# A change to a kernel

A Trainium2 kernel in raw Bass. Each change is traced through the code before it is run; then its result is given, and at the end why.

## The inputs

From the reference program:

~~~python
kernel_name = 'mk_xattn_ffn_d2_seqx_r4_ba8db4'
~~~

The reference program's inputs, by name, type and shape:

~~~text
x: float32 [4, 512, 512]
ctx_2048: float32 [4, 512, 512]
mask_Bx1xS2_ff0: float32 [4, 1, 512]
L0_ffn_Wsh_up: float32 [2, 512, 256]
L0_ffn_Wsh_down: float32 [2, 256, 512]
L0_ffn_Wrt_up: float32 [16, 512, 256]
L0_ffn_Wrt_down: float32 [16, 256, 512]
L0_ffn_W_router: float32 [512, 16]
L1_xattn_Wq: float32 [512, 2048]
L1_xattn_Wk: float32 [512, 2048]
L1_xattn_Wv: float32 [512, 2048]
L1_xattn_Wo: float32 [2048, 512]
L1_ffn_W1: float32 [2048, 512]
L1_ffn_W2: float32 [512, 2048]
L1_ffn_W3: float32 [2048, 512]
~~~

## The kernel

This version passes the check below. Parts that the changes do not touch are left out, as marked.

~~~python
from contextlib import ExitStack
import concourse.bass as bass
from concourse import mybir
F32 = mybir.dt.float32
F32R = mybir.dt.float32r
BF16 = mybir.dt.bfloat16
U32 = mybir.dt.uint32
I32 = mybir.dt.int32
ALU = mybir.AluOpType
ACT = mybir.ActivationFunctionType
AX = mybir.AxisListType
P = 128
B, S, D = 4, 512, 512
KD = D // P
TB = S // P
NT = B * TB
# ... lines 17 to 21 left out
ROUND_MAGIC = 1.5 * 2.0 ** 20
EXPONENT_BITS = 0x7F800000
E_SH, E_RT, DE = 2, 16, 256
E_ALL = E_SH + E_RT
# ... lines 26 to 32 stand in the diff
GH = 256
KG = GH // P
NG = FH // GH
def three_pass(pe, out, w_hi, w_lo, x_hi, x_lo, k_tiles):
    for k in range(k_tiles):
        for j, (w, x) in enumerate(((w_hi, x_hi), (w_hi, x_lo), (w_lo, x_hi))):
            ins = pe.matmul(out, w(k), x(k), start=(k == 0 and j == 0), stop=(k == k_tiles - 1 and j == 2))
    return ins
def f32(ap):
# ... lines 42 to 54 stand in the diff
        self.x_res = x_res
        self.raw = sb("row_stats", [NT, 6])
        self.mean_var = sb("mean_var", [NT, 2])
        self.rstd = sb("rstd", [NT])
# ... lines 59 to 61 left out
        self.chain = ctx.enter_context(nc.semaphore("row_stats_chain"))
# ... lines 63 to 67 left out
    def read(self, dve, g):
        for j in range(TB * g, TB * (g + 1)):
            ins = dve.bn_stats(self.raw[:, j, :], self.x_res[:, j, :])
# ... lines 71 to 91 left out
class RawWeights:
    def __init__(self, nc, ctx, shapes, slices):
        self.slices = slices
        self.raw = {n: ctx.enter_context(nc.sbuf_tensor(f"w{n}_raw", [P] + shape, F32)) for n, shape in shapes.items()}
        self.loaded = {n: ctx.enter_context(nc.semaphore(f"w{n}_in")) for n in shapes}
    def load(self, sp, n, index):
        src = self.slices[n]
        sp.dma_start(self.raw[n][:], src[index] if isinstance(index, int) else src[bass.ds(index, 1)]
                     ).then_inc(self.loaded[n], 16)
class LayerNorm:
    def __init__(self, al, stats, ident, banks, later_banks=None, keep=False):
        self.stats, self.ident, self.banks, self.later_banks = stats, ident, banks, later_banks or banks
        self.keep = keep
        self.xn = al.sb("ln_xn", [NT if keep else TB, D])
# ... lines 106 to 114 left out
    def vector_norm(self, dve, g, nth):
        if nth > 0 and not self.keep:
            dve.wait_ge(self.turned, TB * nth)
        for j in range(TB):
            i = TB * g + j
            dve.tensor_scalar(self.xn[:, self.row(nth, j), :], self.stats.x_res[:, i, :], self.stats.mean_var[:, i, 0:1],
                              self.stats.rstd[:, i:i + 1], ALU.subtract, ALU.mult).then_inc(self.xn_ready, 1)
    def tensor_turn(self, pe, nth, tiles=range(TB), bank_free=None, banks_free=None):
        if banks_free:
            banks_free()
        for j in tiles:
# ... lines 126 to 132 left out
            for k in range(KD):
                ins = pe.transpose(self.bank(nth, j)[:, k * P:(k + 1) * P], self.xn[:, self.row(nth, j), k * P:(k + 1) * P],
                                   self.ident[:, :])
            ins.then_inc(self.turned, 1)
    def scalar_hi(self, act, nth, xT_hi, slot, tiles=range(TB)):
        for j in tiles:
            act.wait_ge(self.turned, TB * nth + j + 1)
            c = (TB * slot + j) * P
            act.activation(xT_hi[:, :, c:c + P], self.bank(nth, j)[:, :].rearrange("p (k t) -> p k t", k=KD),
                           ACT.Copy).then_inc(self.hi_ready, 1)
# ... lines 143 to 148 left out
def batch_product_phase(nc, x, ctx_in, bias, consts, x_res, ident, had, stats):
    with ExitStack() as ctx:
        al = Alloc(nc, ctx, "a")
        raw = al.sb("ctx_raw", [NT, D])
        xn = al.sb("xn", [NT, D])
        scaled = al.sb("scaled", [2, TB, D])
# ... lines 155 to 198 left out
        def _(sp):
            for g in range(B):
                sp.dma_start(x_res[:, TB * g:TB * g + TB, :], tiles(x, g)).then_inc(x_in[g], 16)
            for g in range(B):
                sp.dma_start(raw[:, TB * g:TB * g + TB, :], tiles(ctx_in, g)).then_inc(c_in[g], 16)
            sp.dma_start(ident[:, :], consts[0]).then_inc(const_in, 16)
            sp.dma_start(had_raw[:, :], consts[1]).then_inc(const_in, 16)
            for b in range(B):
                sp.dma_start(bias_bc[:, b, :], bias[b].partition_broadcast(P)).then_inc(bias_in, 16)
        @block.gpsimd
        def _(pool):
# ... lines 210 to 219 left out
            nc.gpsimd.partition_all_reduce(amax_all[:, :], amax[:, :], P,
                                           bass.bass_isa.ReduceOp.max).then_inc(amax_over, 1)
# ... lines 222 to 232 left out
        def _(act):
# ... lines 234 to 244 left out
            act.activation(ident_bf[:, :], ident[:, :], ACT.Copy).then_inc(const_ready, 1)
            act.activation(had[:, :], had_raw[:, :], ACT.Copy).then_inc(const_ready, 1)
# ... lines 247 to 254 left out
            for b in range(B):
# ... lines 256 to 260 left out
                for t in range(TB):
                    act.wait_ge(turned, TB * b + t + 1)
                    act.activation(xqT[:, :, t * P:(t + 1) * P], turn[t].rearrange("p (k t) -> p k t", k=KD),
                                   ACT.Copy).then_inc(turned_out, 1)
        @block.vector
        def _(dve):
# ... lines 267 to 274 left out
            for g in range(B):
                dve.wait_ge(x_in[g], 16)
                stats.read(dve, g)
            stats.finish(dve, 0, B)
            dve.tensor_scalar(neg_mean[:, :], stats.mean_var[:, :, 0], -1.0, None, ALU.mult).then_inc(neg_mean_ready, 1)
            for i in range(TB * (B - 1), TB * B):
                ins = dve.tensor_scalar(xn[:, i, :], x_res[:, i, :], stats.mean_var[:, i, 0:1],
                                        stats.rstd[:, i:i + 1], ALU.subtract, ALU.mult)
# ... lines 283 to 312 left out
            def add(b):
                dve.wait_ge(biased, BIAS_ORDER.index(b) + 1)
                for t in range(TB):
                    i = TB * b + t
                    dve.wait_ge(product, i + 1)
                    dve.scalar_tensor_tensor(out=x_res[:, i, :], in0=banks[t][:, :], scalar=unscale[:, 1:2],
                                             in1=x_res[:, i, :], op0=ALU.mult, op1=ALU.add).then_inc(added, 1)
            lift(0)
            for n in range(1, 2 * B):
                lift(n)
                clip(n - 1)
                if n >= 4 and n % 2 == 0:
                    add(n // 2 - 2)
                    dve.wait_ge(added, TB * (n // 2 - 1))
                    stats.read(dve, n // 2 - 2)
            add(B - 2)
            dve.wait_ge(added, TB * (B - 1))
            stats.read(dve, B - 2)
            clip(2 * B - 1)
            stats.finish(dve, 0, B - 1)
            add(B - 1)
        @block.tensor
        def _(pe):
            pe.wait_ge(const_ready, 2)
            for b in range(B):
# ... lines 338 to 346 left out
                for t in range(TB):
                    if b > 0:
                        pe.wait_ge(added, TB * (b - 1) + t + 1)
                    for k in range(KD):
# ... lines 351 to 356 stand in the diff
    with ExitStack() as ctx:
        al = Alloc(nc, ctx, "e")
        up_raw = al.sb("up_raw", [2, KD, DE])
        up_hi = al.sb("up_hi", [2, KD, DE], F32R)
        up_lo = al.sb("up_lo", [2, KD, DE], F32R)
        down_raw = al.sb("down_raw", [2, KE, D])
        down_hi = al.sb("down_hi", [2, KE, D], F32R)
        down_lo = al.sb("down_lo", [2, KE, D], F32R)
# ... lines 365 to 389 left out
        tile_no = al.sb("tile_no", [NSLOT])
        passed = al.sb("passed", [NSLOT, E_RT])
        tile_f = al.sb("tile_f", [NSLOT])
        tile_expert = al.sb("tile_expert", [NSLOT], I32)
        logitsT = al.sb("logitsT", [S])
        xg = al.sb("xg", [XG_RING, D])
# ... lines 396 to 399 left out
        ln = LayerNorm(al, stats, ident, down_bank, keep=True)
# ... lines 401 to 406 left out
        dense = ExitStack()
        ald = Alloc(nc, dense, "e")
        xT_hi = ald.sb("xT_hi", [KD, 2 * S], F32R)
        xT_lo = ald.sb("xT_lo", [KD, 2 * S], F32R)
# ... lines 411 to 423 stand in the diff
        up_hi_ready = al.sem("up_hi_ready")
        up_ready = al.sem("up_ready")
        down_hi_ready = al.sem("down_hi_ready")
        down_ready = al.sem("down_ready")
# ... lines 428 to 439 left out
        cleared = al.sem("cleared")
# ... lines 441 to 445 left out
        up_done = al.sem("up_done")
# ... lines 447 to 449 left out
        down_done = al.sem("down_done")
        added = al.sem("added")
        xg_in = [al.sem(f"xg_in{i}") for i in range(XG_RING)]
# ... lines 453 to 460 left out
        y_stored = [al.sem(f"y_stored{i}") for i in range(Y_RING)]
        y_back = [al.sem(f"y_back{b}") for b in range(B)]
        combined = al.sem("combined")
        block = ctx.enter_context(nc.Block())
        rows = lambda a: a.rearrange("(k p) n -> p k n", p=P)
        UNITS = B * E_SH
        turned_over = lambda t: t[:, :].rearrange("p (k t) -> p k t", t=P)
        @block.sync
        def _(sp):
            sp.dma_start(router_raw[:, :, :], rows(W_router)).then_inc(router_in, 16)
            for i in range(E_SH):
                sp.dma_start(up_raw[:, i], rows(Wsh_up[i])).then_inc(up_in[i], 16)
                sp.dma_start(down_raw[:, i], rows(Wsh_down[i])).then_inc(down_in[i], 16)
            sp.wait_ge(zeros_ready, 2)
            sp.dma_start(xg_dram.rearrange("(t p) d -> p t d", p=P),
                         xg[:, 0:1, :].to_broadcast([P, NSLOT, D])).then_inc(cleared, 16)
            for name in "qkvo":
                head_weights.load(sp, name, 0)
# ... lines 479 to 490 stand in the diff
                    sp.wait_ge(scattered, 16 * 2 * NT)
                sp.dma_start(xg[:, i % XG_RING, :], xg_dram[i * P:(i + 1) * P, :]).then_inc(xg_in[i % XG_RING], 16)
            def store(i):
                sp.wait_ge(y_ready, i + 1)
                sp.dma_start(y_dram[i * P:(i + 1) * P, :], y_out[:, i % Y_RING, :]).then_inc(y_stored[i % Y_RING], 16)
# ... lines 496 to 504 stand in the diff
        def _(pool):
            pool.memset(zeros[:, :], 0.0).then_inc(zeros_ready, 1)
            pool.memset(xg[:, 0, :], 0.0).then_inc(zeros_ready, 1)
            pool.wait_ge(zeros_ready, 1)
            pool.wait_ge(router_in, 16)
            pool.tensor_copy(router_hi[:, :, :], router_raw[:, :, :]).then_inc(router_hi_ready, 1)
            pool.wait_ge(router_hi_ready, 1)
# ... lines 512 to 520 stand in the diff
                pool.tensor_tensor(up_hi[:, i], up_raw[:, i], zero.to_broadcast([P, KD, DE]),
                                   ALU.add).then_inc(up_hi_ready, 1)
                pool.wait_ge(up_hi_ready, i + 1)
                pool.tensor_tensor(up_lo[:, i], up_raw[:, i], f32(up_hi[:, i]), ALU.subtract).then_inc(up_ready, 1)
# ... lines 525 to 531 stand in the diff
            pool.memset(chosen[:, NT, :], 0.0).then_inc(const_ready, 1)
            for i in range(2):
                pool.memset(run[i][:, 0:8], 0.0).then_inc(const_ready, 1)
            pool.iota(tile_no[:, :], [[1, NSLOT]], base=0, channel_multiplier=0,
# ... lines 536 to 539 left out
            def butterfly_load(c):
                if c > 0:
                    pool.wait_ge(w2_out, 16 * c)
                pool.dma_start(w2a[:, :], W2[c * P:(c + 1) * P, :]).then_inc(w2_in, 16)
# ... lines 544 to 553 left out
            def butterfly_store(c):
                pool.wait_ge(w2_step, 8 * (c + 1))
                pool.dma_start(W2_scratch[c * P:(c + 1) * P, :], w2a[:, :]).then_inc(w2_out, 16)
# ... lines 557 to 563 left out
            for i in range(2):
                pool.wait_ge(slots_ready, i + 1)
                for j in range(NT):
                    pool.indirect_dma_start(
# ... lines 568 to 574 stand in the diff
                    butterfly_store(2)
                if n == 17:
                    butterfly_load(3)
                if n % 4 == 3 and 20 <= n < 36:
# ... lines 579 to 581 left out
            for i in range(Y_RING):
                pool.wait_ge(y_stored[i], 16 * len(range(i, NSLOT, Y_RING)))
            for b in range(B):
                if b >= 2:
                    pool.wait_ge(combined, 2 * TB * (b - 1))
                for i in range(2):
                    for t in range(TB):
                        pool.indirect_dma_start(
                            y_in[:, 2 * TB * (b % 2) + TB * i + t, :], None, y_dram[:, :],
                            bass.IndirectOffsetOnAxis(ap=slot[i][:, TB * b + t:TB * b + t + 1], axis=0),
                            bounds_check=NSLOT * P - 1, oob_is_err=False).then_inc(y_back[b], 16)
        @block.scalar
        def _(act):
            def unit(s):
                for k in range(KE):
                    act.wait_ge(up_done, s * KE + k + 1)
                    u_bank = up_bank[s % 2][k]
                    act.activation(u_bank[:, :], u_bank[:, :], ACT.Gelu).then_inc(gelu_ready, 1)
                    act.wait_ge(gelu_ready, s * KE + k + 1)
                    if s >= 2 and k == 0:
                        act.wait_ge(down_done, (s - 1) * TB)
                    act.activation(mid_hi[:, s % 2, k], u_bank[:, :], ACT.Copy).then_inc(mid_hi_ready, 1)
            def logitsT_out(b):
                act.wait_ge(routed, b + 1)
                act.activation(logitsT[0:E_RT, :], logitsT_bank, ACT.Copy).then_inc(logitsT_ready, 1)
            def logits_out(b):
                act.wait_ge(logits_turned, b + 1)
                act.activation(logits[:, TB * b:TB * (b + 1), :], logits_bank, ACT.Copy).then_inc(logits_ready, 1)
            def turned_hi(b):
                if b >= 2:
                    act.wait_ge(up_done, (2 * b - 2) * KE)
# ... lines 613 to 629 left out
            logits_out(3)
            act.wait_ge(shifted, 1)
            act.activation(probs[:, :, :], probs[:, :, :], ACT.Exp).then_inc(exp_ready, 1)
            unit(5)
# ... lines 634 to 646 stand in the diff
                    act.wait_ge(up_done, UNITS * KE)
                if n >= 2:
                    act.wait_ge(g_up_done, n - 1)
                act.activation(xgT_hi[:, n % 2], turned_over(xgT_bank[n % 2]), ACT.Copy).then_inc(xgT_hi_ready, 1)
            def gelu(n):
                act.wait_ge(g_up_done, n + 1)
                if n == 0:
                    act.wait_ge(down_done, UNITS * TB)
                if n >= 2:
                    act.wait_ge(gmid_turned, n - 1)
                act.activation(gmid[:, n % 2, :], mid_bank[n % 2][:, 0:DE], ACT.Gelu).then_inc(gmid_ready, 1)
            def mid_turn_hi(n):
# ... lines 659 to 661 left out
                act.activation(midT_hi[:, n % 2], turned_over(midT_bank[n % 2])[:, 0:KE],
                               ACT.Copy).then_inc(midT_hi_ready, 1)
            def out(n):
                act.wait_ge(g_down_done, n + 1)
                if n >= Y_RING:
                    act.wait_ge(y_stored[n % Y_RING], 16 * (n // Y_RING))
                act.activation(y_out[:, n % Y_RING, :], y_bank[n % 2][:, :], ACT.Copy).then_inc(y_ready, 1)
# ... lines 669 to 673 left out
            for n in range(NSLOT):
                mid_turn_hi(n)
                if n + 2 < NSLOT:
                    turn_hi(n + 2)
                    split_up(n + 2)
                if n + 1 < NSLOT:
# ... lines 680 to 682 left out
        def _(dve):
# ... lines 684 to 690 left out
            def low(s):
                for k in range(KE):
                    dve.wait_ge(mid_hi_ready, s * KE + k + 1)
                    dve.tensor_tensor(mid_lo[:, s % 2, k], up_bank[s % 2][k][:, :], f32(mid_hi[:, s % 2, k]),
                                      ALU.subtract).then_inc(mid_ready, 1)
            def add(s):
                for t in range(TB):
                    n = s * TB + t
                    dve.wait_ge(down_done, n + 1)
                    x_tile = x_res[:, TB * (s // 2) + t, :]
# ... lines 701 to 722 left out
            def assign():
# ... lines 724 to 740 left out
                link(dve.tensor_tensor(passed[0:1], tile_no[0:1, :].unsqueeze(2).to_broadcast([1, NSLOT, E_RT]),
                                       run[0][0:1, 8:].unsqueeze(1).to_broadcast([1, NSLOT, E_RT]), ALU.is_ge))
# ... lines 743 to 748 left out
            stats.compute(dve, B - 1)
# ... lines 750 to 767 left out
            low(6)
            assign()
            add(5)
            low(7)
            add(6)
# ... lines 773 to 788 stand in the diff
                                  ALU.subtract).then_inc(xgT_ready, 1)
            def mid_turn_lo(n):
                dve.wait_ge(midT_hi_ready, n + 1)
                dve.tensor_tensor(midT_lo[:, n % 2], turned_over(midT_bank[n % 2])[:, 0:KE], f32(midT_hi[:, n % 2]),
                                  ALU.subtract).then_inc(midT_ready, 1)
            split_up(0)
            turn_lo(0)
            split_down(0)
# ... lines 797 to 805 stand in the diff
            for b in range(B):
                dve.wait_ge(y_back[b], 16 * 2 * TB)
                for i in range(2):
                    if i == 1:
                        dve.wait_ge(combined, 2 * TB * b + TB)
                    for t in range(TB):
                        j = TB * b + t
                        dve.scalar_tensor_tensor(out=x_res[:, j, :], in0=y_in[:, 2 * TB * (b % 2) + TB * i + t, :],
                                                 scalar=gate[i][:, j:j + 1], in1=x_res[:, j, :], op0=ALU.mult,
                                                 op1=ALU.add).then_inc(combined, 1)
                if b < 2:
                    dve.wait_ge(combined, 2 * TB * (b + 1))
                    stats.compute(dve, b)
        @block.tensor
        def _(pe):
# ... lines 821 to 829 left out
            def turn_logits(b):
                pe.wait_ge(logitsT_ready, b + 1)
                for t in range(TB):
                    ins = pe.transpose(logits_bank[:, t, :], logitsT[0:E_RT, t * P:(t + 1) * P],
                                       ident[0:E_RT, 0:E_RT])
                ins.then_inc(logits_turned, 1)
            def up(s):
                b, e = s // 2, s % 2
                cols = slice((b % 2) * S, (b % 2 + 1) * S)
                if b == 0:
                    pe.wait_ge(up_ready, e + 1)
                pe.wait_ge(ln.lo_ready, TB * (b + 1))
                for k in range(KE):
                    if s >= 2:
                        pe.wait_ge(mid_ready, (s - 2) * KE + k + 1)
                    ks = slice(k * P, (k + 1) * P)
                    three_pass(pe, up_bank[s % 2][k][:, :], lambda c: up_hi[:, e, c, ks], lambda c: up_lo[:, e, c, ks],
                               lambda c: xT_hi[:, c, cols], lambda c: xT_lo[:, c, cols], KD).then_inc(up_done, 1)
            def down(s):
                e = s % 2
                if s < 2:
                    pe.wait_ge(down_ready, e + 1)
                pe.wait_ge(mid_ready, (s + 1) * KE)
                for t in range(TB):
# ... lines 854 to 857 left out
                    three_pass(pe, down_bank[n % 3][:, :], lambda k: mid_hi[:, s % 2, k, ts],
                               lambda k: mid_lo[:, s % 2, k, ts], lambda k: down_hi[:, e, k, :],
                               lambda k: down_lo[:, e, k, :], KE).then_inc(down_done, 1)
# ... lines 861 to 899 left out
            def turn(n):
                pe.wait_ge(xg_in[n % XG_RING], 16 * (n // XG_RING + 1))
                if n < 2:
                    pe.wait_ge(mid_ready, (UNITS - 1) * KE)
                else:
                    pe.wait_ge(xgT_ready, n - 1)
                for k in range(KD):
                    ins = pe.transpose(xgT_bank[n % 2][:, k * P:(k + 1) * P], xg[:, n % XG_RING, k * P:(k + 1) * P],
                                       ident[:, :])
                ins.then_inc(xg_turned, 1)
            def g_up(n):
                pe.wait_ge(up_ready, E_SH + n + 1)
                pe.wait_ge(xgT_ready, n + 1)
                if n < 2:
                    pe.wait_ge(mid_ready, UNITS * KE)
# ... lines 915 to 917 left out
                three_pass(pe, mid_bank[r][:, 0:DE], lambda k: xgT_hi[:, r, k, :], lambda k: xgT_lo[:, r, k, :],
                           lambda k: up_hi[:, r, k, :], lambda k: up_lo[:, r, k, :], KD).then_inc(g_up_done, 1)
            def turn_mid(n):
# ... lines 921 to 923 left out
                elif n == 1:
                    pe.wait_ge(added, UNITS * TB)
# ... lines 926 to 928 left out
                for k in range(KE):
                    ins = pe.transpose(midT_bank[r][:, k * P:(k + 1) * P], gmid[:, r, k * P:(k + 1) * P], ident[:, :])
                ins.then_inc(gmid_turned, 1)
            def g_down(n):
                pe.wait_ge(down_ready, E_SH + n + 1)
                pe.wait_ge(midT_ready, n + 1)
                if n < 2:
                    pe.wait_ge(added, UNITS * TB)
# ... lines 937 to 939 left out
                three_pass(pe, y_bank[r][:, :], lambda k: midT_hi[:, r, k, :], lambda k: midT_lo[:, r, k, :],
                           lambda k: down_hi[:, r, k, :], lambda k: down_lo[:, r, k, :], KE).then_inc(g_down_done, 1)
# ... lines 942 to 944 left out
            for n in range(NSLOT):
                if n + 2 < NSLOT:
                    turn(n + 2)
                turn_mid(n)
# ... lines 949 to 954 stand in the diff
        W = PAIRS * S
        xT_hi = al.sb("xT_hi", [KD, W], F32R)
        xT_lo = al.sb("xT_lo", [KD, W], F32R)
        cT_hi = al.sb("cT_hi", [KD, W], F32R)
        cT_lo = al.sb("cT_lo", [KD, W], F32R)
        c_raw = al.sb("c_raw", [PAIRS, TB, D])
        names = ("q", "k", "v")
        w_raw, w_in = head_weights.raw, head_weights.loaded
        w_hi = {n: al.sb(f"w{n}_hi", [KD, HD], F32R) for n in names}
        w_lo = {n: al.sb(f"w{n}_lo", [KD, HD], F32R) for n in names}
        w_hi["o"] = al.sb("wo_hi", [D], F32R)
        w_lo["o"] = al.sb("wo_lo", [D], F32R)
# ... lines 967 to 976 left out
        out_bank = [al.ps(f"out{t}", [D]) for t in range(2)]
        qv_bank = al.ps("qv", [S])
        ko_bank = al.ps("ko", [S])
        ln = LayerNorm(al, stats, ident, score_bank)
        sem = al.sem
# ... lines 982 to 1004 left out
        block = ctx.enter_context(nc.Block())
        UNITS = H * 2
# ... lines 1007 to 1009 left out
        def _(sp):
            def load(r, h):
                for n in "qkvo":
                    sp.wait_ge(w_ready[n], H * r + h)
                    head_weights.load(sp, n, h)
            for r in range(PAIRS):
                for i in range(2):
                    if r > 0:
                        sp.wait_ge(c_turned, 2 * TB * (r - 1) + TB * (i + 1))
                    sp.dma_start(c_raw[:, i], ctx_in[2 * r + i].rearrange("(t p) d -> p t d", p=P)).then_inc(c_in[i], 16)
                if r == 0:
                    for name in "132":
                        group_weights.load(sp, name, 0)
                else:
                    load(r, 0)
                with sp.Fori(1, H) as h:
                    load(r, h)
        @block.gpsimd
        def _(pool):
            def split(n, r, h, last_use):
                zero = zeros[:, 0:1].to_broadcast([P, D]) if n == "o" else zeros[:, :].unsqueeze(2).to_broadcast([P, KD, HD])
                pool.wait_ge(w_in[n], (H * r + h + 1) * 16)
                if last_use is not None:
                    pool.wait_ge(*last_use)
                pool.tensor_tensor(w_hi[n][:], w_raw[n][:], zero, ALU.add).then_inc(w_hi_ready[n], 1)
                pool.wait_ge(w_hi_ready[n], H * r + h + 1)
                pool.tensor_tensor(w_lo[n][:], w_raw[n][:], f32(w_hi[n][:]), ALU.subtract).then_inc(w_ready[n], 1)
            def split_all(r, h, first):
                units_before = UNITS * r + h * 2
# ... lines 1039 to 1048 left out
        def _(act):
            def query(r, u):
                act.wait_ge(q_done, UNITS * r + u + 1)
                act.activation(q_hi[:, :], qv_bank[:, :], ACT.Copy, scale=SCALE).then_inc(q_hi_ready, 1)
            def key(r, u):
                act.wait_ge(k_done, UNITS * r + u + 1)
                act.activation(k_hi[:, :], ko_bank[:, :], ACT.Copy).then_inc(k_hi_ready, 1)
            def values(r, u):
                act.wait_ge(v_done, UNITS * r + u + 1)
                act.activation(vT[:, :], qv_bank[:, :], ACT.Copy).then_inc(vT_ready, 1)
            def values_hi(r, u):
                act.wait_ge(v_turned, UNITS * r + u + 1)
                act.activation(v_hi[:, :, :], out_bank[0][:, :].rearrange("p (t d) -> p t d", t=TB),
                               ACT.Copy).then_inc(v_hi_ready, 1)
            def inputs(r, i, half):
                for t in (2 * half, 2 * half + 1):
                    act.wait_ge(c_turned, TB * (2 * r + i) + t + 1)
                    c = (TB * i + t) * P
                    act.activation(cT_hi[:, :, c:c + P], fourths(out_bank[t % 2]), ACT.Copy).then_inc(c_hi_ready, 1)
            def unit(r, u, last):
                n = UNITS * r + u
                for t in range(TB):
                    act.wait_ge(max_ready, n * TB + (t + 1))
                    act.activation(probs[:, t, :], score_bank[t][:, :], ACT.Exp, bias=neg_max[:, t:t + 1],
                                   accum_out=total[:, t:t + 1]).then_inc(exp_ready, 1)
                act.wait_ge(inv_ready, n + 1)
                for t in range(TB):
                    act.activation(probs[:, t, :], probs[:, t, :], ACT.Copy,
# ... lines 1077 to 1080 left out
                for t in range(TB):
                    act.wait_ge(p_turned, n * TB + (t + 1))
                    act.activation(pT_hi[:, :, t * P:(t + 1) * P], fourths(score_bank[t]),
                                   ACT.Copy).then_inc(p_hi_ready, 1)
# ... lines 1085 to 1087 left out
                act.activation(o_hi[:, :], ko_bank[:, :], ACT.Copy).then_inc(o_hi_ready, 1)
                if not last:
                    values_hi(r, u + 1)
            for r in range(PAIRS):
# ... lines 1092 to 1104 left out
                unit(r, UNITS - 2, False)
                unit(r, UNITS - 1, True)
        @block.vector
        def _(dve):
            def project_q(r, u):
                n = UNITS * r + u
# ... lines 1111 to 1113 left out
            def project_k(r, u):
                n = UNITS * r + u
                dve.wait_ge(k_hi_ready, n + 1)
                dve.tensor_tensor(k_lo[:, :], ko_bank[:, :], f32(k_hi[:, :]), ALU.subtract).then_inc(k_ready, 1)
            def values_lo(r, u):
                dve.wait_ge(v_hi_ready, UNITS * r + u + 1)
                dve.tensor_tensor(v_lo[:, :, :], out_bank[0][:, :].rearrange("p (t d) -> p t d", t=TB),
                                  f32(v_hi[:, :, :]), ALU.subtract).then_inc(v_ready, 1)
            def add(r, u, b, t):
                dve.wait_ge(out_done, (UNITS * r + u) * TB + (t + 1))
                x_tile = x_res[:, TB * (2 * r + b) + t, :]
# ... lines 1125 to 1181 left out
        def _(pe):
# ... lines 1183 to 1193 left out
            def project_k(r, u, h, b):
                n = UNITS * r + u
                if not (isinstance(u, int) and u == 0 and r == 0):
                    if isinstance(u, int) and u == 0:
                        pe.wait_ge(o_ready, UNITS * r)
# ... lines 1199 to 1201 left out
            def project_v(r, u, h, b):
                pe.wait_ge(q_ready, UNITS * r + u + 1)
# ... lines 1204 to 1271 left out
            for r in range(PAIRS):
                if r > 0:
                    pe.wait_ge(added, UNITS * r * TB)
                    pe.wait_ge(p_ready, UNITS * r * TB)
# ... lines 1276 to 1297 left out
def hadamard_ffn_phase(nc, x_res, ident, had, stats, group_weights, out):
    with ExitStack() as ctx:
        al = Alloc(nc, ctx, "f")
# ... lines 1301 to 1304 left out
        up_hi = [[al.sb(f"w{n}_hi{i}", [KD, GH], F32R) for n in (1, 3)] for i in range(2)]
        up_lo = [[al.sb(f"w{n}_lo{i}", [KD, GH], F32R) for n in (1, 3)] for i in range(2)]
        w2T_hi, w2T_lo = al.sb("w2T_hi", [KG, D], F32R), al.sb("w2T_lo", [KG, D], F32R)
        down_hi, down_lo = al.sb("down_hi", [2, KG, D], F32R), al.sb("down_lo", [2, KG, D], F32R)
# ... lines 1309 to 1314 left out
        sem = al.sem
# ... lines 1316 to 1324 left out
        down_done = sem("down_done")
# ... lines 1326 to 1339 left out
        def _(sp):
# ... lines 1341 to 1350 left out
        def _(act):
            def prepare(g, i, j):
                act.wait_ge(prep_turned, g * PREP + (j + 1))
                bank = down_bank[j % KG]
                if j < 2 * KG:
                    act.activation(prep_dst(i, j, 0), fourths(bank), ACT.Copy).then_inc(prep_hi_ready, 1)
# ... lines 1357 to 1359 left out
            def unit(u, b, between=None):
# ... lines 1361 to 1367 left out
                for k in range(KG):
                    act.wait_ge(mid_done, u * KG + (k + 1))
                    act.activation(mid_hi[:, b % 2, k, :], lin_bank[k][:, :], ACT.Copy).then_inc(mid_hi_ready, 1)
# ... lines 1371 to 1398 left out
        def _(dve):
# ... lines 1400 to 1420 left out
            def group(g, i, last, start=False):
                for b in range(B):
# ... lines 1423 to 1428 left out
                    for t in range(TB):
                        dve.wait_ge(down_done, g * (B * TB) + (b * TB + t + 1))
# ... lines 1431 to 1458 left out
        def _(pe):
            def prepare(g, i, j, unit_before):
# ... lines 1461 to 1466 left out
                if kind < 2:
                    pe.wait_ge((w1_in, w3_in)[kind], (g + 1) * 16)
                    for c in range(KD):
                        ins = pe.transpose(bank[:, c * P:(c + 1) * P], raw[kind][:, k, c * P:(c + 1) * P], ident[:, :])
                elif kind == 2:
                    pe.wait_ge(w2_in, (g + 1) * 16)
                    for c in range(KD):
                        ins = pe.transpose(bank[:, c * P:(c + 1) * P], w2_raw[:, c, k * P:(k + 1) * P], ident[:, :])
                else:
                    pe.wait_ge(prep_ready, g * PREP + (2 * KG + k + 1))
                    pe.matmul(bank[:, :], had[:, :], w2T_hi[:, k, :], start=True, stop=False)
                    ins = pe.matmul(bank[:, :], had[:, :], w2T_lo[:, k, :], start=False, stop=True)
                ins.then_inc(prep_turned, 1)
            def up(u, g, i, b):
# ... lines 1481 to 1483 left out
                for k in range(KG):
# ... lines 1485 to 1487 left out
                    for kind, bank, done in ((0, gate_bank[k], gate_done), (1, lin_bank[k], lin_done)):
                        three_pass(pe, bank[:, :], lambda c: up_hi[i][kind][:, c, ks],
                                   lambda c: up_lo[i][kind][:, c, ks], lambda c: xT_hi[:, c, cols],
                                   lambda c: xT_lo[:, c, cols], KD).then_inc(done, 1)
            def group(g, i, start, last):
                for b in range(B):
# ... lines 1494 to 1503 left out
                    for t in range(TB):
# ... lines 1505 to 1509 left out
                        three_pass(pe, down_bank[t][:, :], lambda k: mid_hi[:, b % 2, k, ts],
                                   lambda k: mid_lo[:, b % 2, k, ts], lambda k: down_hi[:, i, k, :],
                                   lambda k: down_lo[:, i, k, :], KG).then_inc(down_done, 1)
# ... lines 1513 to 1537 left out
def build(nc, x, ctx_in, bias, Wsh_up, Wsh_down, Wrt_up, Wrt_down, W_router, Wq, Wk, Wv, Wo, W1, W2, W3, consts, out):
    W2_scratch = nc.dram_tensor("W2_outer_hadamard", (D, FH), F32, kind="Internal").ap()
    with ExitStack() as ctx:
        x_res = ctx.enter_context(nc.sbuf_tensor("x_res", [P, NT, D], F32))
        ident = ctx.enter_context(nc.sbuf_tensor("ident", [P, P], F32))
        had = ctx.enter_context(nc.sbuf_tensor("had", [P, P], F32R))
        stats = RowStats(nc, ctx, x_res)
        head_slices = {n: w.rearrange("(k p) (h c) -> h p k c", p=P, c=HD) for n, w in zip("qkv", (Wq, Wk, Wv))}
        head_slices["o"] = Wo.rearrange("(h p) n -> h p n", p=P)
        head_weights = RawWeights(nc, ctx, {"q": [KD, HD], "k": [KD, HD], "v": [KD, HD], "o": [D]}, head_slices)
        batch_product_phase(nc, x, ctx_in, bias, consts, x_res, ident, had, stats)
        experts_phase(nc, Wsh_up, Wsh_down, Wrt_up, Wrt_down, W_router, W2, W2_scratch, x_res, ident, stats,
                      head_weights)
        group_slices = {n: w.rearrange("(g k p) d -> g p k d", k=KG, p=P) for n, w in (("1", W1), ("3", W3))}
        group_slices["2"] = W2_scratch.rearrange("(c p) (g n) -> g p c n", p=P, n=GH)
        group_weights = RawWeights(nc, ctx, {"1": [KG, D], "3": [KG, D], "2": [KD, GH]}, group_slices)
        attention_phase(nc, ctx_in, x_res, ident, stats, head_weights, group_weights)
        hadamard_ffn_phase(nc, x_res, ident, had, stats, group_weights, out)
_INS = ["x", "ctx_2048", "mask_Bx1xS2_ff0", "L0_ffn_Wsh_up", "L0_ffn_Wsh_down", "L0_ffn_Wrt_up", "L0_ffn_Wrt_down",
        "L0_ffn_W_router", "L1_xattn_Wq", "L1_xattn_Wk", "L1_xattn_Wv", "L1_xattn_Wo", "L1_ffn_W1", "L1_ffn_W2",
        "L1_ffn_W3"]
def kernel(**inputs):
    import numpy as np
    import concourse.bacc as bacc
# ... lines 1562 to 1566 left out
    consts = np.stack([np.eye(128, dtype=np.float32), hadamard.astype(np.float32)])
    nc = bacc.Bacc("TRN2", target_bir_lowering=False, num_devices=1)
    arrays, args = {}, []
    for name, a in [(n, inputs[n]) for n in _INS] + [("consts", consts)]:
        a = np.ascontiguousarray(a)
        arrays[f"in_{name}_dram"] = a
        args.append(nc.dram_tensor(f"in_{name}_dram", a.shape, mb.dt.from_np(a.dtype), kind="ExternalInput").ap())
# ... lines 1574 to 1577 left out
~~~

## The check

Each version is built for the chip and then run in the instruction-level simulator with its race detector on. The run must end, and the outputs must be finite and agree with the reference within bounds. A version can fail by a data race, a semaphore race, a deadlock, NaN or inf, wrong values, a read of memory that it has not written, or a refusal by the build. The simulator fills memory that was never written with NaN and refuses most reads of bytes that still belong to an earlier tile.

## Change 1, to the kernel above

~~~diff
--- before.py
+++ after.py
@@ -26,7 +26,7 @@
 KE = DE // P
 K_TOP = 2
 NSLOT = (K_TOP * B * S + E_RT * (P - 1)) // P
-XG_RING, Y_RING = 3, 3
+XG_RING, Y_RING, RAW_RING, STORE_LAG = 3, 3, 4, 6
 H, HD = 16, 128
 PAIRS = B // 2
 FH = 2048
@@ -42,13 +42,16 @@
     return ap.bitcast(F32)
 class Alloc:
     def __init__(self, nc, ctx, tag):
-        self.nc, self.ctx, self.tag = nc, ctx, tag
+        self.nc, self.ctx, self.tag, self.sems = nc, ctx, tag, []
     def sb(self, name, shape, dt=F32):
         return self.ctx.enter_context(self.nc.sbuf_tensor(f"{self.tag}_{name}", [P] + shape, dt))
     def ps(self, name, shape, dt=F32):
         return self.ctx.enter_context(self.nc.psum_tensor(f"{self.tag}_{name}", [P] + shape, dt))
     def sem(self, name):
-        return self.ctx.enter_context(self.nc.semaphore(f"{self.tag}_{name}"))
+        self.sems.append(self.nc.alloc_semaphore(f"{self.tag}_{name}"))
+        return self.sems[-1]
+    def clear_sems(self):
+        self.nc.clear_and_free_semaphores(self.sems)
 class RowStats:
     def __init__(self, nc, ctx, x_res):
         sb = lambda name, shape, dt=F32: ctx.enter_context(nc.sbuf_tensor(name, [P] + shape, dt))
@@ -351,6 +354,7 @@
                         ins = pe.matmul(banks[t][:, :], xqT[:, k, t * P:(t + 1) * P], cq[:, b % 2, k, :],
                                         start=(k == 0), stop=(k == KD - 1))
                     ins.then_inc(product, 1)
+    al.clear_sems()
 def experts_phase(nc, Wsh_up, Wsh_down, Wrt_up, Wrt_down, W_router, W2, W2_scratch, x_res, ident, stats, head_weights):
     xg_dram = nc.dram_tensor("tokens_by_expert", (NSLOT * P, D), F32, kind="Internal").ap()
     y_dram = nc.dram_tensor("outputs_by_expert", (NSLOT * P, D), F32, kind="Internal").ap()
@@ -411,13 +415,15 @@
         mid_hi = ald.sb("mid_hi", [2, KE, S], F32R)
         mid_lo = ald.sb("mid_lo", [2, KE, S], F32R)
         dense.close()
+        up_raws = [up_raw[:, 0], up_raw[:, 1], *(al.sb(f"up_raw{i}", [KD, DE])[:, :, :] for i in (2, 3))]
+        down_raws = [down_raw[:, 0], down_raw[:, 1], *(al.sb(f"down_raw{i}", [KE, D])[:, :, :] for i in (2, 3))]
         xgT_hi, xgT_lo = al.sb("xgT_hi", [2, KD, P], F32R), al.sb("xgT_lo", [2, KD, P], F32R)
         gmid = al.sb("gmid", [2, DE])
         midT_hi, midT_lo = al.sb("midT_hi", [2, KE, P], F32R), al.sb("midT_lo", [2, KE, P], F32R)
         y_out = al.sb("y_out", [Y_RING, D])
         y_in = xn
-        up_in = [al.sem(f"up_in{i}") for i in range(2)]
-        down_in = [al.sem(f"down_in{i}") for i in range(2)]
+        up_in = [al.sem(f"up_in{i}") for i in range(RAW_RING)]
+        down_in = [al.sem(f"down_in{i}") for i in range(RAW_RING)]
         router_in = al.sem("router_in")
         router_hi_ready = al.sem("router_hi_ready")
         router_ready = al.sem("router_ready")
@@ -479,12 +485,17 @@
             up_flat = Wrt_up.rearrange("e (k p) m -> e p k m", p=P)
             down_flat = Wrt_down.rearrange("e (k p) m -> e p k m", p=P)
             def load(i):
-                r = i % 2
+                r = (E_SH + i) % RAW_RING
                 expert = sp.value_load(tile_expert[0:1, i:i + 1], min_val=0, max_val=E_RT - 1)
-                sp.wait_ge(up_ready, E_SH + i if i >= 2 else i + 1)
-                sp.dma_start(up_raw[:, r], up_flat[bass.ds(expert, 1)]).then_inc(up_in[r], 16)
-                sp.wait_ge(down_ready, E_SH + i if i >= 2 else i + 1)
-                sp.dma_start(down_raw[:, r], down_flat[bass.ds(expert, 1)]).then_inc(down_in[r], 16)
+                if i < RAW_RING - E_SH:
+                    sp.wait_ge(up_done, UNITS * KE)
+                    sp.wait_ge(down_done, UNITS * TB)
+                else:
+                    sp.wait_ge(up_ready, E_SH + i - RAW_RING + 1)
+                sp.dma_start(up_raws[r], up_flat[bass.ds(expert, 1)]).then_inc(up_in[r], 16)
+                if i >= RAW_RING - E_SH:
+                    sp.wait_ge(down_ready, E_SH + i - RAW_RING + 1)
+                sp.dma_start(down_raws[r], down_flat[bass.ds(expert, 1)]).then_inc(down_in[r], 16)
                 if i >= XG_RING:
                     sp.wait_ge(xg_turned, i - XG_RING + 1)
                 if i == 0:
@@ -496,9 +507,9 @@
             sp.wait_ge(map_ready, 1)
             for i in range(NSLOT):
                 load(i)
-                if i >= 3:
-                    store(i - 3)
-            for i in range(NSLOT - 3, NSLOT):
+                if i >= STORE_LAG:
+                    store(i - STORE_LAG)
+            for i in range(NSLOT - STORE_LAG, NSLOT):
                 store(i)
             sp.wait_ge(w2_out, 16 * (D // P))
         @block.gpsimd
@@ -512,9 +523,9 @@
             pool.tensor_tensor(router_lo[:, :, :], router_raw[:, :, :], f32(router_hi[:, :, :]),
                                ALU.subtract).then_inc(router_ready, 1)
             zero = zeros[:, :].unsqueeze(2)
-            def split_down(i, n):
+            def split_down(n):
                 pool.wait_ge(down_hi_ready, n + 1)
-                pool.tensor_tensor(down_lo[:, i], down_raw[:, i], f32(down_hi[:, i]),
+                pool.tensor_tensor(down_lo[:, n % 2], down_raws[n % RAW_RING], f32(down_hi[:, n % 2]),
                                    ALU.subtract).then_inc(down_ready, 1)
             for i in range(E_SH):
                 pool.wait_ge(up_in[i], 16)
@@ -525,7 +536,7 @@
                 pool.wait_ge(down_in[i], 16)
                 pool.tensor_tensor(down_hi[:, i], down_raw[:, i], zero[:, 0:KE].to_broadcast([P, KE, D]),
                                    ALU.add).then_inc(down_hi_ready, 1)
-                split_down(i, i)
+                split_down(i)
             for e in range(E_RT):
                 pool.memset(rank[:, :, e:e + 1], float(E_RT - e)).then_inc(const_ready, 1)
             pool.memset(ones[:, :], 1.0).then_inc(const_ready, 1)
@@ -568,7 +579,7 @@
                         xg_dram[:, :], bass.IndirectOffsetOnAxis(ap=slot[i][:, j:j + 1], axis=0), xn[:, j, :], None,
                         bounds_check=NSLOT * P - 1, oob_is_err=False).then_inc(scattered, 16)
             for n in range(NSLOT):
-                split_down(n % 2, E_SH + n)
+                split_down(E_SH + n)
                 if n % 4 == 3 and n < 16:
                     butterfly(2, n // 4)
                 if n == 16:
@@ -634,13 +645,13 @@
             unit(6)
             unit(7)
             def split_up(n):
-                r = n % 2
-                act.wait_ge(up_in[r], 16 * (n // 2 + 2))
+                r, w = n % 2, E_SH + n
+                act.wait_ge(up_in[w % RAW_RING], 16 * (w // RAW_RING + 1))
                 if n < 2:
                     act.wait_ge(up_done, (UNITS - 1 + n) * KE)
                 else:
                     act.wait_ge(g_up_done, n - 1)
-                act.activation(up_hi[:, r], up_raw[:, r], ACT.Copy).then_inc(up_hi_ready, 1)
+                act.activation(up_hi[:, r], up_raws[w % RAW_RING], ACT.Copy).then_inc(up_hi_ready, 1)
             def turn_hi(n):
                 act.wait_ge(xg_turned, n + 1)
                 if n == 0:
@@ -773,16 +784,16 @@
             add(7)
             def split_up(n):
                 dve.wait_ge(up_hi_ready, E_SH + n + 1)
-                dve.tensor_tensor(up_lo[:, n % 2], up_raw[:, n % 2], f32(up_hi[:, n % 2]),
+                dve.tensor_tensor(up_lo[:, n % 2], up_raws[(E_SH + n) % RAW_RING], f32(up_hi[:, n % 2]),
                                   ALU.subtract).then_inc(up_ready, 1)
             def split_down(n):
-                r = n % 2
-                dve.wait_ge(down_in[r], 16 * (n // 2 + 2))
+                r, w = n % 2, E_SH + n
+                dve.wait_ge(down_in[w % RAW_RING], 16 * (w // RAW_RING + 1))
                 if n < 2:
                     dve.wait_ge(down_done, (UNITS - 1 + n) * TB)
                 else:
                     dve.wait_ge(g_down_done, n - 1)
-                dve.tensor_copy(down_hi[:, r], down_raw[:, r]).then_inc(down_hi_ready, 1)
+                dve.tensor_copy(down_hi[:, r], down_raws[w % RAW_RING]).then_inc(down_hi_ready, 1)
             def turn_lo(n):
                 dve.wait_ge(xgT_hi_ready, n + 1)
                 dve.tensor_tensor(xgT_lo[:, n % 2], turned_over(xgT_bank[n % 2]), f32(xgT_hi[:, n % 2]),
@@ -797,9 +808,9 @@
             split_up(1)
             turn_lo(1)
             for n in range(NSLOT):
+                mid_turn_lo(n)
                 if n + 1 < NSLOT:
                     split_down(n + 1)
-                mid_turn_lo(n)
                 if n + 2 < NSLOT:
                     turn_lo(n + 2)
                     split_up(n + 2)
@@ -949,6 +960,7 @@
                 if n + 1 < NSLOT:
                     g_up(n + 1)
                 g_down(n)
+    al.clear_sems()
 def attention_phase(nc, ctx_in, x_res, ident, stats, head_weights, group_weights):
     with ExitStack() as ctx:
         al = Alloc(nc, ctx, "t")
~~~

### Trace

1. Hunks in order.
 - Constants: `RAW_RING` 4 and `STORE_LAG` 6 are added.
 - `Alloc.sem` now calls `nc.alloc_semaphore` and records the handle; `clear_sems` calls `nc.clear_and_free_semaphores`.
 - The batch-product and experts phases end with `al.clear_sems()`.
 - `up_raws`/`down_raws`: four slots each, two of them new SBUF tensors allocated after `dense.close()`. `up_in`/`down_in` grow to four semaphores.
 - `load(i)` uses slot `(E_SH + i) % RAW_RING` with new waits; the store lag goes from 3 to 6.
 - Pool `split_down` takes one index.
 - ACT `split_up`, DVE `split_up` and DVE `split_down` use the new slots and counts.
 - DVE `mid_turn_lo(n)` moves ahead of `split_down(n + 1)`.

2. Space and overlay. The dense tensors are xT_hi 4*1024*4 = 16 KiB, xT_lo 16 KiB, mid_hi 2*2*512*4 = 8 KiB and mid_lo 8 KiB, 48 KiB in all. What is allocated after the close: four raw slots of 4 KiB = 16, xgT 8, gmid 2, midT 4, y_out 6, so 36 KiB. The peak does not rise. If allocation follows the printed order, the raw slots cover xT_hi (0-16), xgT/gmid/midT and the start of y_out cover xT_lo (16-32), and the rest of y_out covers mid_hi (32-36).

3. Can a raw DMA land on xT_hi while it is still read? `load(0)` and `load(1)` (slots 2, 3) run after `sp.wait_ge(up_done, UNITS * KE)`, 16, and `sp.wait_ge(down_done, UNITS * TB)`, 32. All `up(s)` matmuls are then done. The vector engine's read of xT_hi for xT_lo precedes `ln.lo_ready`, which `up` waits on. Router matmuls of b=3 precede `logits_out(3)`, which stands before `unit(5)` on ACT; `unit(7)` feeds `mid_ready` and so `down(7)`. Thus down_done 32 follows them by semaphores. The overlay is ordered.

4. The other shifted tensors. xgT_hi is first written after ACT's `act.wait_ge(up_done, UNITS * KE)`, and xgT_lo after `xgT_hi_ready`. gmid waits `down_done` 32. midT follows gmid through the PE transpose. y_out, now partly over mid_hi, is written after `g_down_done`, a PE matmul behind every dense one; matmuls complete in program order, as the Trainium skill's TensorE page states. None of them arrives early.

5. Could the new SP wait on down_done 32 deadlock with `turn(0)`, which waits `xg_in[0]` from `load(0)`? That would need `turn(0)` ahead of `down(7)` on PE. `turn` is defined after hidden lines 861-899, and only the three lines 942-944 separate the end of `g_down` from the slot loop. The loop starts with `turn(n + 2)` and `g_up(n + 1)`, so `turn(0)`, `turn(1)` and `g_up(0)` must be called in those three. The dense calls therefore lie earlier. On DVE, `assign()` comes before `low(7)`, so `map_ready` does not wait on SP either. No cycle.

6. Ring counts. load(0) r=2, load(1) r=3, load(2) r=0 with up_ready >= 1, load(3) r=1 with >= 2, load(4) r=2 with >= 3. up_ready 1 and 2 are Pool's dense splits, and 3 is `split_up(0)`, the last reader of slot 2. Each low part waits on its high part, so both readers are done. A middle trip, load(20): slot 2, up_ready >= 19, which is w=18, the slot's former tenant. down_ready uses the same arithmetic and is counted by Pool's low split, which follows DVE's `tensor_copy`. NSLOT = 6128 // 128 = 47, so load(46) has w=48, slot 0, and waits for 45, w=44. Right.

7. Arrival counts. w=2: `up_in[2]` >= 16. w=4: `up_in[0]` >= 32, dense 16 plus load(2). w=48: 16*13, and slot 0 receives w=0,4,...,48, which is 13 loads. Only one DMA per semaphore is outstanding, since step 6 gates the next, so the skill's DMA warning about two transfers sharing a count does not bite.

8. Does Pool keep slot parity? `down_lo[:, n % 2]` with n = E_SH + m has m's parity, as E_SH is 2; `down_raws[n % RAW_RING]` matches w. Overwriting down_lo for m >= 2 follows `down_hi_ready`, behind DVE's wait on `g_down_done, n - 1`. The last reader of that slot is g_down(m-2). Closed.

9. Store lag 6 against Y_RING 3. out(n) waits for store(n-3), which SP issues after load(n+3). load(n+3) needs up_ready and down_ready n+2 (the splits of n-1) and xg_turned n+1 (turn(n)). turn(n) is issued on PE in iteration n-2. The splits of n-1 come on ACT and DVE in iterations n-3 and n-2. The store before it, store(n-4), needs out(n-4). None of these depends on out(n). In the tail, out(46) needs store(43), which the last loop issues after out(43). No cycle.

10. Reordered DVE loop. Formerly `split_down(n + 1)` waited g_down_done >= n before `mid_turn_lo(n)`. Does midT_lo lose its write-after-read guard? The last reader of slot n%2 is g_down(n-2). `split_down(n)`, in iteration n-1, waited g_down_done >= n-1, which means g_down(n-2) done. For n=2 that is `split_down(2)` waiting for 1. Guard kept. Progress: turn_mid(n) comes after turn(n+2), which needs load(n+2), down_ready n+1 and xgT_ready n+1, all from earlier DVE iterations. g_down(n) needs `split_down(n)`, also earlier. Hidden waits in `turn_mid` and `mid_turn_hi` are not visible.

11. Operands. The new raw tensors are float32 SBUF views of the same shapes: ACT copies, DVE subtracts and copies, Pool subtracts, as legal as the slot-0 forms. The DMA writes them before the first read (step 7).

12. Semaphore clearing. `al.clear_sems()` stands outside the `with`, so the Block has closed before it. Are increments still outstanding? Raw loads are all awaited, y_stored is awaited by Pool, y_back by DVE, w2_out by SP. Is the clear ordered before the next phase's first increment on a reused number, for example SP's early DMAs? That depends on Block's exit and on `clear_and_free_semaphores`, which no printed line decides; the Trainium skill does not say. Attention and the FFN never clear, so their numbers stay distinct.

13. Weighing. Ring arithmetic, overlay, reorder and store lag all close. The riskiest new access is the DMA into `up_raws[2]` over xT_hi, closed by `sp.wait_ge(up_done, UNITS * KE)` with the `down_done` wait. The residual doubt is the clear at the phase borders, which would show as a semaphore race. Forecast: the version passes.

Verdict before the run: it passes the check (chance of passing: 77 in 100).

### Result

The version failed with a semaphore race.

~~~text
SemaphoreRace: SP (I-657) increments semaphore 117:e_router_in from 0 to 16 but is not ordered after Pool (I-653), which cleared it: on hardware the increment may land before that and be discarded.
~~~

## Trying a fix

Step 12 raised this border: `clear_sems` in the batch phase emits Pool's I-653, and SP's I-657 loads the router on reused semaphore 117, `e_router_in`, from 0 to 16. Every engine needs ordering after the clear; one barrier inside `clear_sems` serves both phase borders.

~~~diff
--- before.py
+++ after.py
@@ -53,4 +53,5 @@
     def clear_sems(self):
         self.nc.clear_and_free_semaphores(self.sems)
+        self.nc.all_engine_barrier()
 class RowStats:
     def __init__(self, nc, ctx, x_res):
~~~

The barrier puts SP's first DMA, and every other engine's first increment in the next phase, after Pool's clear. Both calls of `clear_sems` get it, so the border into attention closes too. No ring count or SBUF total moves. The remaining risks are whether the barrier call is available on `nc` under this name, and a fault later in the experts phase that the early stop hid. Steps 3, 6 and 9 hold and speak against the latter. Chance of passing: 84 in 100.

The patched version passed the check.

The run confirms that a barrier after the clear closes the reported pair. The pass covers both phase borders, though no run tested the call at the attention border alone; the patched version was not run on a chip. The patch cures the fault and keeps the bulk clear and the new rings. It gives up any overlap of Pool's clear with the other engines' first instructions. The printed code shows no third call of `clear_sems` to mend.

## Why change 1 failed

An increment must be ordered after the clear of its semaphore; the message gives this rule, and the Trainium skill's architecture page agrees that engines synchronise only through semaphores. Before the change the semaphores came from `nc.semaphore` inside the phase's `ExitStack`, and no `clear_sems` was called. A chip could be harmed: with the increment lost, `pool.wait_ge(router_in, 16)` would never be met. Not run.

The trace in hindsight. Step 12 asked the right question and named SP's early DMAs, then dropped it: "no printed line decides". Step 13 even named the failure class. Step 12 left open that Block's exit or something inside the clear might hold the other engines back. The printed code showed enough for a fault forecast: the call frees the numbers, the next `Alloc` takes semaphores from the same pool, and SP's first DMA carries no wait. Block's exit comes before the clear, so it cannot order what follows. Unless the clear ended in a barrier or the next Block opened with one, neither of which anything printed suggests, that pair is unordered.

The same step's "Attention and the FFN never clear, so their numbers stay distinct" holds only between those two phases and does not keep them off numbers freed earlier. The second `al.clear_sems()` frees the experts' numbers just before attention allocates, so attention faced the same exposure; the failing run stopped before showing it, and the patched version has the barrier there too.

Step 13 ranked this as residual doubt although step 12 had left it open. The recounted ring figures hold: NSLOT 47, 36 KiB against 48, 13 loads into slot 0, and the waits of load(20) and load(46).

To carry over. When a change clears and frees semaphores between phases, check whether the next phase can receive the same numbers, and find the wait or barrier that puts every other engine's first increment of such a number after the clear; without one, count it as a race.
